# A change to a kernel

A Trainium2 kernel in Tile for eight cores. Each change is traced through the code before it is run; then its result is given, and at the end why.

## The inputs

From the reference program:

~~~python
kernel_name = 'mk_macaron_d2_jaxref_r8_10a10f'
~~~

The reference program's inputs, by name, type and shape, before any split over the cores:

~~~text
L0_attn_x: bfloat16 [8, 256, 128]
L0_attn_gamma: bfloat16 [128]
L0_attn_beta: bfloat16 [128]
L0_attn_W_in: bfloat16 [128, 256]
L0_attn_conv_w: bfloat16 [3, 1, 128]
L0_attn_conv_b: bfloat16 [128]
L0_attn_W_xp: bfloat16 [128, 64]
L0_attn_W_Bg: bfloat16 [128, 16]
L0_attn_W_Cg: bfloat16 [128, 16]
L0_attn_W_dt: bfloat16 [64, 128]
L0_attn_b_dt: bfloat16 [128]
L0_attn_W_Bp: bfloat16 [16, 128]
L0_attn_W_Cp: bfloat16 [16, 128]
L0_attn_A: bfloat16 [128]
L0_attn_D_skip: bfloat16 [128]
L0_attn_W_out: bfloat16 [128, 128]
L0_ffn_Wr1: bfloat16 [128, 32]
L0_ffn_br1: bfloat16 [32]
L0_ffn_Wr2: bfloat16 [32, 8]
L0_ffn_br2: bfloat16 [8]
L0_ffn_Ws1: bfloat16 [128, 512]
L0_ffn_bs1: bfloat16 [512]
L0_ffn_Ws2: bfloat16 [512, 128]
L0_ffn_bs2: bfloat16 [128]
L0_ffn_We1: bfloat16 [8, 128, 512]
L0_ffn_be1: bfloat16 [8, 512]
L0_ffn_We2: bfloat16 [8, 512, 128]
L0_ffn_be2: bfloat16 [8, 128]
L1_attn_splat_positions: bfloat16 [64, 128]
L1_attn_splat_log_scales: bfloat16 [64]
L1_attn_splat_amplitudes: bfloat16 [64]
L1_attn_Wv: bfloat16 [128, 128]
L1_attn_Wo: bfloat16 [128, 128]
L1_ffn_W_r: bfloat16 [128, 128]
L1_ffn_W_k: bfloat16 [128, 128]
L1_ffn_W_v: bfloat16 [128, 128]
L1_ffn_mu_r: bfloat16 [128]
L1_ffn_mu_k: bfloat16 [128]
~~~

## The kernel

This version passes the check below.

~~~python
import math
import concourse.bass as bass
import concourse.tile as tile
from concourse import mybir
F32 = mybir.dt.float32
BF16 = mybir.dt.bfloat16
F16 = mybir.dt.float16
U32 = mybir.dt.uint32
ALU = mybir.AluOpType
ACT = mybir.ActivationFunctionType
AX = mybir.AxisListType
E = mybir.EngineType
LNEXP = "natural_log_exp_and_others"
SILU = "silu_and_others"
def input_shard_spec():
    return {"L0_attn_x": (("core_a", "core_b", "hbm"), None, None)}
def kernel(tc, ins, outs):
    nc = tc.nc
    V, S, G, T, SP = nc.vector, nc.scalar, nc.gpsimd, nc.tensor, nc.sync
    with (
        tc.tile_pool(name="sb", bufs=1) as sb,
        tc.tile_pool(name="hp", bufs=5) as hp,
        tc.tile_pool(name="wk", bufs=2) as wk,
        tc.tile_pool(name="ps", bufs=1, space=bass.MemoryType.PSUM) as ps,
        tc.manual_schedule(engines={E.Activation, E.SP, E.DVE, E.PE, E.Pool}),
    ):
        def st(shape, dt, name):
            return sb.tile(shape, dt, name=name)
        def big():
            return ps.tile([128, 4, 256], F32, name="psA", tag="A", bufs=2)
        def mid(shape=(128, 2, 256), dt=F32):
            return ps.tile(list(shape), dt, name="psB", tag="B", bufs=2)
        def pst(tag, shape, dt=F32):
            return ps.tile(shape, dt, name="ps" + tag, tag=tag, bufs=2)
        def row(n):
            return ins[n].rearrange("(o i) -> o i", o=1)
        xb = st([128, 2, 128], BF16, "xb")
        SP.dma_start(out=xb[:], in_=ins["L0_attn_x"][0].rearrange("(p j) d -> p j d", j=2))
        S.preload_act_table_set(LNEXP)
        vecs = st([8, 128], BF16, "vecs")
        vnames = ("L0_attn_gamma", "L0_attn_beta", "L0_attn_conv_b", "L0_attn_b_dt", "L0_attn_A", "L0_attn_D_skip",
                  "L1_ffn_mu_r", "L1_ffn_mu_k")
        w1raw = st([128, 9, 512], BF16, "w1raw")
        w2 = st([128, 9, 512], BF16, "w2")
        bc = st([128, 9, 512], BF16, "bc")
        wr1 = st([128, 32], BF16, "wr1")
        wr1bc = st([128, 32], BF16, "wr1bc")
        def load_w1(a, b):
            src = ins["L0_ffn_Ws1"].rearrange("(o d) i -> d o i", o=1) if a == 8 else \
                ins["L0_ffn_We1"][a:b].rearrange("e d i -> d e i")
            SP.dma_start(out=w1raw[:, a:b, :], in_=src)
        def load_w2(a, b):
            src = ins["L0_ffn_Ws2"].rearrange("(p c) n -> p (c n)", c=4) if a == 8 else \
                ins["L0_ffn_We2"][a:b].rearrange("e (p c) n -> p e (c n)", c=4)
            SP.dma_start(out=w2[:, 8, :] if a == 8 else w2[:, a:b, :], in_=src)
        def load_bc(a, b):
            if a == 8:
                SP.dma_start(out=bc[:, 8, :], in_=ins["L0_ffn_Ws1"][127:128, :].partition_broadcast(128))
                return
            SP.dma_start(out=bc[:, a:b, :],
                         in_=ins["L0_ffn_We1"][a:b, 127:128, :].rearrange("e o i -> (o e) i").partition_broadcast(128))
        NB = 2
        load_w1(0, 1)
        load_w1(1, 3)
        SP.dma_start(out=wr1[:], in_=ins["L0_ffn_Wr1"][:, :])
        SP.dma_start(out=wr1bc[:], in_=ins["L0_ffn_Wr1"][127:128, :].partition_broadcast(128))
        load_bc(2, 4)
        load_w1(3, 4)
        load_w2(0, 2)
        load_w1(4, 6)
        load_bc(4, 6)
        load_w2(2, 4)
        load_w1(6, 8)
        load_bc(6, 8)
        load_w2(4, 6)
        load_w1(8, 9)
        load_bc(8, 9)
        load_w2(6, 8)
        load_w2(8, 9)
        w_in = st([128, 256], BF16, "w_in")
        SP.dma_start(out=w_in[:], in_=ins["L0_attn_W_in"][:, :])
        cwb = st([128, 3, 128], BF16, "cwb")
        SP.dma_start(out=cwb[:], in_=ins["L0_attn_conv_w"].rearrange("k o d -> (o k) d").partition_broadcast(128))
        w_out = st([128, 128], BF16, "w_out")
        SP.dma_start(out=w_out[:], in_=ins["L0_attn_W_out"][:, :])
        for i in (0, 1, 2, 3, 6, 7):
            SP.dma_start(out=vecs[i:i + 1, :], in_=row(vnames[i]))
        lw = st([128, 5, 128], BF16, "lw")
        lnames = ("L1_ffn_W_r", "L1_ffn_W_k", "L1_ffn_W_v", "L1_attn_Wv", "L1_attn_Wo")
        for i in range(4):
            SP.dma_start(out=lw[:, i, :], in_=ins[lnames[i]][:, :])
        spl = st([64, 128], BF16, "spl")
        SP.dma_start(out=spl[:], in_=ins["L1_attn_splat_positions"][:, :])
        SP.dma_start(out=lw[:, 4, :], in_=ins[lnames[4]][:, :])
        load_bc(0, 2)
        wz = st([128, 512], BF16, "wz")
        V.memset(wz[:], 0.0)
        w1z = st([128, 512], F16, "w1z")
        V.memset(w1z[:], 0.0)
        def warm(n):
            p = mid((128, 512))
            for _ in range(n):
                T.matmul(p[:], wz[:, 0:128], wz[:], start=True, stop=True)
        warm(8)
        eps1 = st([128, 2], F32, "eps1")
        V.memset(eps1[:, 0:1], 1e-5)
        V.memset(eps1[:, 1:2], 1e-10)
        xnT_F = [st([128, 256], F16, f"xnTF{i}") for i in range(2)]
        rh = [st([128, 256], F32, f"rh{i}") for i in range(2)]
        wgs = [st([128, 2, 128], F32, f"wg{i}") for i in range(2)]
        wgTs = [st([128, 2, 128], F16, f"wgT{i}") for i in range(2)]
        wr1d = st([128, 128], F16, "wr1d")
        wr2 = st([128, 8], F32, "wr2")
        V.memset(wr1d[:], 0.0)
        V.memset(wr2[:], 0.0)
        def zero_pad(eng, i):
            eng.memset(rh[i][:], 0.0)
            eng.memset(rh[i][32:33, :], 1.0)
            eng.memset(xnT_F[i][96:128, :], 1.0)
            eng.memset(wgs[i][:], 0.0)
            eng.memset(wgs[i][:, :, 8:9], 0.5)
        zero_pad(V, 0)
        iota = st([128, 2, 8], F32, "iota")
        for e in range(8):
            V.memset(iota[:, :, e:e + 1], float(e))
        def eye(dt, name):
            t = st([128, 128], dt, name)
            G.memset(t[:], 0.0)
            G.affine_select(out=t[:], in_=t[:], compare_op=ALU.not_equal, fill=1.0, base=0,
                            pattern=[[-1, 128]], channel_multiplier=1)
            return t
        idh = eye(F16, "idh")
        b1c = st([128, 4], F32, "b1c")
        G.dma_start(out=b1c[:], in_=ins["L0_ffn_be1"][0].rearrange("(p c) -> p c", c=4))
        G.dma_start(out=w1z[127:128, :], in_=ins["L0_ffn_be1"][1:2, :])
        G.dma_start(out=wr1d[127:128, 0:32], in_=row("L0_ffn_br1"))
        G.dma_start(out=wr2[0:32, :], in_=ins["L0_ffn_Wr2"][:, :])
        G.dma_start(out=wr2[32:33, :], in_=row("L0_ffn_br2"))
        w1 = st([128, 9, 512], F16, "w1")
        G.dma_start(out=w1[127:128, 0:8, :], in_=ins["L0_ffn_be1"].rearrange("(o e) i -> o e i", o=1))
        G.dma_start(out=w1[127:128, 8, :], in_=row("L0_ffn_bs1"))
        idf = eye(F32, "idf")
        wcat = st([128, 112], BF16, "wcat")
        G.dma_start(out=wcat[:, 0:64], in_=ins["L0_attn_W_xp"][:, :])
        G.dma_start(out=wcat[:, 64:80], in_=ins["L0_attn_W_Bg"][:, :])
        G.dma_start(out=wcat[:, 96:112], in_=ins["L0_attn_W_Cg"][:, :])
        wup = st([112, 128], BF16, "wup")
        G.dma_start(out=wup[0:64, :], in_=ins["L0_attn_W_dt"][:, :])
        G.dma_start(out=wup[64:80, :], in_=ins["L0_attn_W_Bp"][:, :])
        G.dma_start(out=wup[96:112, :], in_=ins["L0_attn_W_Cp"][:, :])
        b2 = st([9, 128], F16, "b2")
        G.dma_start(out=b2[0:8, :], in_=ins["L0_ffn_be2"][:, :])
        G.dma_start(out=b2[8:9, :], in_=row("L0_ffn_bs2"))
        b2d = st([128, 128], F16, "b2d")
        G.memset(b2d[:], 0.0)
        G.memset(wgTs[0][:], 0.0)
        G.tensor_tensor(w1[0:127, 8, :], w1raw[0:127, 8, :], bc[0:127, 8, :], ALU.subtract)
        G.tensor_scalar(b2d[0:9, :], b2[:], 2.0, None, ALU.mult)
        idb = st([128, 128], BF16, "idb")
        G.tensor_copy(idb[:], idf[:])
        for i in (4, 5):
            G.dma_start(out=vecs[i:i + 1, :], in_=row(vnames[i]))
        winf = st([128, 128], F32, "winf")
        wconv = st([128, 3, 128], F32, "wconv")
        for k in range(3):
            G.tensor_tensor(wconv[:, k, :], w_in[:, 0:128], cwb[:, k, :], ALU.mult)
        G.tensor_copy(winf[:], w_in[:, 128:256])
        woutf = st([128, 128], F32, "woutf")
        G.tensor_copy(woutf[:], w_out[:])
        xT = st([128, 258], F32, "AxT")
        G.memset(xT[:, 0:1], 0.0)
        G.memset(xT[:, 257:258], 0.0)
        la = st([64, 2], F32, "la")
        for i, n in enumerate(("L1_attn_splat_log_scales", "L1_attn_splat_amplitudes")):
            G.dma_start(out=la[:, i:i + 1], in_=ins[n].rearrange("(p o) -> p o", o=1))
        ones = st([128, 128], F32, "ones")
        G.memset(ones[:], 1.0)
        onesh = st([128, 64], F16, "onesh")
        G.memset(onesh[:], 1.0)
        G.memset(wgTs[1][:], 0.0)
        zero_pad(G, 1)
        ge = st([128, 2, 128], BF16, "ge")
        G.memset(ge[:], 0.0)
        a2 = st([128, 1], F32, "a2")
        G.memset(a2[:], 0.0)
        cm = {}
        for n in "KL":
            cm[n] = st([128, 257], F16, n + "xh")
            G.memset(cm[n][:, 0:1], 0.0)
        Kxt = st([128, 257], F32, "Kxt")
        G.memset(Kxt[:, 0:1], 0.0)
        v1 = st([128, 2, 129], BF16, "v1")
        G.memset(v1[:, :, 128:129], 1.0)
        def pair(shape, dt, name):
            return [st(shape, dt, f"{name}{j}") for j in range(2)]
        def stats(x, name):
            mv = pair([128, 2], F32, name + "mv")
            bs = [wk.tile([128, 6], F32, name="bs", tag="bs") for _ in range(2)]
            for j in range(2):
                V.bn_stats(bs[j][:], x[:, j, :])
            for j in range(2):
                V.bn_aggr(mv[j][:], bs[j][:])
            return mv
        def rstd_of(mv, name, a=1.0, which=0):
            l, r = pair([128, 1], F32, name + "ln"), pair([128, 1], F32, name + "rs")
            for j in range(2):
                S.activation(l[j][:], mv[j][:, 1:2], ACT.Ln, bias=eps1[:, which:which + 1], scale=a)
            for j in range(2):
                S.activation(r[j][:], l[j][:], ACT.Exp, scale=-0.5)
            return r, l
        def normalize(x, mv, r, dt, name):
            xn = pair([128, 128], dt, name + "xn")
            for j in range(2):
                V.tensor_scalar(xn[j][:], x[:, j, :], mv[j][:, 0:1], r[j][:], ALU.subtract, ALU.mult)
            return xn
        def transpose2(xn, dt, tag="B"):
            p = [pst(tag, [128, 128], dt) for _ in range(2)]
            for j in range(2):
                T.transpose(p[j][:], xn[j][:], (idh if dt == F16 else idf)[:])
            return p
        def tview(ap):
            return ap.rearrange("q (p j) -> q j p", j=2)
        def derive_w1(e):
            V.tensor_tensor(w1[0:127, e, :], w1raw[0:127, e, :], bc[0:127, e, :], ALU.subtract)
        def moe(x, idx, first, steps, fill, prep=None):
            nm = f"F{idx}"
            mv = stats(x, nm)
            r, _ = rstd_of(mv, nm)
            S.preload_act_table_set(SILU)
            fill()
            xn = normalize(x, mv, r, F16, nm)
            if first:
                V.tensor_tensor(wr1d[0:127, 0:32], wr1[0:127, :], wr1bc[0:127, :], ALU.subtract)
            p = transpose2(xn, F16)
            xnT = xnT_F[idx]
            if first:
                xnP = st([128, 256], F16, nm + "xnP")
                for j in range(2):
                    V.tensor_copy(xnP[:, j * 128:(j + 1) * 128], p[j][:])
            for j in range(2):
                V.tensor_copy(xnT[0:127, j * 128:(j + 1) * 128], p[j][0:127])
            pr = mid((128, 256))
            lg = st([128, 2, 8], F32, nm + "lg")
            m8 = st([128, 2, 8], F32, nm + "m8")
            i8 = st([128, 2, 8], U32, nm + "i8")
            dd = st([128, 2, 8], F32, nm + "dd")
            ex = st([128, 2, 8], F32, nm + "ex")
            dn = st([128, 2, 8], F32, nm + "dn")
            sm = st([128, 2], F32, nm + "sm")
            q = st([128, 2], F32, nm + "q")
            sel = st([128, 2, 2, 8], F32, nm + "sel")
            sel2 = st([128, 2, 2, 8], F32, nm + "sel2")
            wg = wgs[idx]
            def router1():
                T.matmul(pr[:], wr1d[:], xnT[:], start=True, stop=True)
                if first:
                    V.tensor_scalar(rh[idx][0:32, :], pr[0:32, :], 0.0, None, ALU.max)
                else:
                    S.activation(rh[idx][0:32, :], pr[0:32, :], ACT.Relu)
            def router2():
                pl = mid((128, 2, 8))
                for j in range(2):
                    T.matmul(pl[:, j, :], rh[idx][:, j * 128:(j + 1) * 128], wr2[:], start=True, stop=True)
                V.tensor_copy(lg[:], pl[:])
                for j in range(2):
                    V.max(m8[:, j, :], lg[:, j, :])
                V.tensor_tensor(dd[:], m8[:], m8[:, :, 0:1].broadcast_to([128, 2, 8]), ALU.subtract)
            def tanh1():
                S.activation(ex[:], dd[:], ACT.Tanh, scale=0.5)
            def gates():
                i8f = st([128, 2, 2], F32, nm + "i8f")
                for j in range(2):
                    V.max_index(i8[:, j, :], m8[:, j, :], lg[:, j, :])
                V.tensor_scalar(dn[:], ex[:], -1.0, 1.0, ALU.mult, ALU.add)
                V.tensor_copy(i8f[:], i8[:, :, 0:2])
                V.reciprocal(dn[:], dn[:])
                V.tensor_tensor(sel[:, 0, :, :], iota[:], i8f[:, :, 0:1].broadcast_to([128, 2, 8]), ALU.is_equal)
                V.scalar_tensor_tensor(ex[:], ex[:], 1.0, dn[:], ALU.add, ALU.mult)
                V.tensor_tensor(sel[:, 1, :, :], iota[:], i8f[:, :, 1:2].broadcast_to([128, 2, 8]), ALU.is_equal)
                V.reduce_sum(sm[:], ex[:], axis=AX.X)
                V.tensor_tensor(sel2[:, 0, :, :], sel[:, 0, :, :], sel[:, 1, :, :], ALU.add)
                V.reciprocal(sm[:], sm[:])
                V.tensor_tensor(sel2[:, 1, :, :], sel[:, 0, :, :], sel[:, 1, :, :], ALU.subtract)
                V.scalar_tensor_tensor(q[:], ex[:, :, 1], 1.0, sm[:], ALU.subtract, ALU.mult)
                V.tensor_scalar(sel2[:], sel2[:], 0.25, None, ALU.mult)
            def gates_final():
                S.activation(q[:], q[:], ACT.Tanh, scale=-0.25)
                for j in range(2):
                    V.scalar_tensor_tensor(wg[:, j, 0:8], sel2[:, 1, j, :], q[:, j:j + 1], sel2[:, 0, j, :],
                                           ALU.mult, ALU.add)
            acc = st([128, 2, 128], F32, nm + "acc")
            wgT = wgTs[idx]
            hh, pas = {}, {}
            def layer1(e):
                raw = first and e < NB
                w, xs = (w1raw, xnP) if raw else (w1, xnT)
                if raw and e == 0:
                    pa = pas[e] = [t[:, i, :] for t in [pst("Y", [128, 2, 256]) for _ in range(2)] for i in range(2)]
                else:
                    pas[e] = big()
                    pa = [pas[e][:, c, :] for c in range(4)]
                for c in range(4) if raw and e == 0 else (0, 2, 1, 3):
                    lw_ = w[:, e, :].rearrange("q (p c) -> q c p", c=4)[:, c, :]
                    T.matmul(pa[c], lw_, xs[:], start=True, stop=not (raw and e == 1))
                    if raw and e == 1 and c in (2, 3):
                        for b in (c - 2, c):
                            T.matmul(pa[b], w1z.rearrange("q (p c) -> q c p", c=4)[:, b, :], xnT[:],
                                     start=False, stop=True)
            def silu(e):
                pa = pas[e]
                h = hh[e] = hp.tile([128, 4, 256], F16, name="h", tag="h")
                if first and e == 0:
                    for c in range(4):
                        S.activation(h[:, c, :], pa[c], ACT.Silu, bias=b1c[:, c:c + 1])
                elif e == 8:
                    for j in range(2):
                        S.activation(h[:, :, j * 128:(j + 1) * 128], pa[:, :, j * 128:(j + 1) * 128], ACT.Silu)
                else:
                    S.activation(h[:], pa[:], ACT.Silu)
            pys = {}
            def layer2(e):
                h = hh[e]
                if e == 8:
                    py = [pst(t, [128, 128])[:] for t in "YB"]
                else:
                    pt = pst("YYBB"[e % 4], [128, 2, 128])
                    py = [pt[:, j, :] for j in range(2)]
                pys[e] = py
                for j in range(2):
                    if e == 8:
                        T.matmul(py[j], wgT[:, j, :], b2d[:], start=True, stop=False)
                    for c in range(4):
                        T.matmul(py[j], h[:, c, j * 128:(j + 1) * 128], w2[:, e, c * 128:(c + 1) * 128],
                                 start=(c == 0 and e < 8), stop=(c == 3))
            def accum(e):
                for j in range(2):
                    V.scalar_tensor_tensor(acc[:, j, :], pys[e][j], 0.5 if e == 8 else wg[:, j, e:e + 1],
                                           (x if e == 0 else acc)[:, j, :], ALU.mult, ALU.add)
            def gates_t():
                pw = mid((128, 2, 128))
                for j in range(2):
                    T.transpose(pw[:, j, :], wg[:, j, :], idf[:])
                S.copy(wgT[0:9], pw[0:9])
            for step in steps.split():
                k, a = step.rstrip("0123456789"), step[len(step.rstrip("0123456789")):]
                a = [int(a)] if a else []
                {"L": layer1, "S": silu,
                 "M": layer2, "A": accum, "D": derive_w1, "Ra": router1, "Rb": router2, "Ta": tanh1,
                 "G": gates, "Tb": gates_final, "Wt": gates_t, "P": prep}[k](*a)
            S.preload_act_table_set(LNEXP)
            return acc
        wcatT = st([112, 128], BF16, "wcatT")
        wdbc = st([128, 3, 128], F32, "wdbc")
        PT = []
        def prep_transposes():
            PT.append(pst("A", [128, 136], BF16))
            pt = PT[0]
            T.transpose(pt[0:80, 0:128], wcat[:, 0:80], idb[:])
            T.transpose(pt[96:112, 0:128], wcat[:, 96:112], idb[:])
            T.transpose(pt[:, 128:136], vecs[0:8, :], idb[0:8, 0:8])
        x1 = moe(xb, 0, True, """
            L0 S0 D2 Ra L1 S1 D3 Rb Ta D4 L2 S2 G M0 L3 S3 D5 Tb M1 L4 S4 D6 A0 M2 L5 S5 A1 M3 L6 D7 A2 S6
            M4 L7 A3 S7 Wt M5 L8 A4 S8 A5 M6 A6 M7 A7 M8 A8 P""", lambda: None, prep_transposes)
        vt = st([128, 8], F32, "vt")
        gamma, beta, convb, bdt, Acol, Dcol, mur, muk = [vt[:, i:i + 1] for i in range(8)]
        lwT = st([128, 4, 128], BF16, "lwT")
        mu1 = st([128, 2], F32, "mu1")
        qc = st([64, 1], F32, "qc")
        pm2 = st([128, 64], F16, "pm2")
        pT = st([128, 64], F32, "pT")
        pT2 = st([128, 64], F32, "pT2")
        wvo = st([128, 128], F16, "wvo")
        qd = st([64, 64], F32, "qd")
        qb = st([128, 64], F32, "qb")
        wr_f = st([128, 2, 128], F32, "wr_f")
        wr_h = st([128, 2, 128], F16, "wr_h")
        wk_h = st([128, 2, 128], F16, "wk_h")
        wv_q = st([128, 128], BF16, "wv_q")
        pt = PT[0]
        S.copy(wcatT[0:80, :], pt[0:80, 0:128])
        S.copy(wcatT[96:112, :], pt[96:112, 0:128])
        S.copy(vt[:], pt[:, 128:136])
        mv = stats(x1, "A")
        r2, _ = rstd_of(mv, "A2", 1.0 + 1e-5, 1)
        pt2 = pst("A", [128, 640], BF16)
        for i in range(4):
            T.transpose(pt2[:, i * 128:128 + i * 128], lw[:, i, :], idb[:])
        T.transpose(pt2[:, 512:576], spl[:], idb[0:64, 0:64])
        warm(1)
        for i, (a, b) in enumerate(((0, 64), (64, 80), (96, 112))):
            pm = pst("BBY"[i], [128, 128])
            T.matmul(pm[:], wcatT[a:b, :], wup[a:b, :], start=True, stop=True)
            if i < 2:
                V.tensor_copy(wdbc[:, i, :], pm[:])
        warm(3)
        r, _ = rstd_of(mv, "A")
        S.activation(qc[:], la[:, 0:1], ACT.Exp, scale=-2.0)
        S.preload_act_table_set(SILU)
        xn = normalize(x1, mv, r2, F32, "A")
        V.tensor_copy(wdbc[:, 2, :], pm[:])
        p = transpose2(xn, F32)
        warm(2)
        xTv = tview(xT[:, 1:257])
        for j in range(2):
            V.tensor_scalar(xTv[:, j, :], p[j][:], gamma, beta, ALU.mult, ALU.add)
        H = [slice(0, 128), slice(128, 256)]
        pz = pst("Y", [128, 256])
        T.matmul(pz[:], winf[:], xT[:, 1:257], start=True, stop=True)
        px = [pst("A", [128, 128]), pst("Y", [128, 128])]
        for h in range(2):
            for k in range(3):
                T.matmul(px[h][:], wconv[:, k, :], xT[:, h * 128 + k:h * 128 + k + 128], start=(k == 0), stop=(k == 2))
        S.copy(lwT[:], pt2[:, 0:512].rearrange("q (i f) -> q i f", i=4))
        sz = st([128, 256], F32, "sz")
        S.activation(sz[:], pz[:], ACT.Silu)
        xa = [st([128, 128], F32, f"xa{h}") for h in range(2)]
        for h in range(2):
            S.activation(xa[h][:], px[h][:], ACT.Silu, bias=convb)
        S.preload_act_table_set(LNEXP)
        xg = st([128, 256], F32, "xg")
        for h in range(2):
            G.tensor_scalar(xg[:, H[h]], xa[h][:], Dcol, None, ALU.mult)
            G.tensor_tensor(xg[:, H[h]], xg[:, H[h]], sz[:, H[h]], ALU.mult)
        base = st([128, 2, 128], F32, "Abase")
        nm_, r1 = pair([128, 1], F32, "Anm"), pair([128, 1], F32, "Ar1")
        for j in range(2):
            V.scalar_tensor_tensor(nm_[j][:], mv[j][:, 0:1], -1.0, r[j][:], ALU.mult, ALU.mult)
            V.tensor_scalar(r1[j][:], r[j][:], 1.0, None, ALU.add)
        V.tensor_scalar(pm2[:], pt2[:, 512:576], -2.0, None, ALU.mult)
        V.tensor_copy(pT[:], pt2[:, 512:576])
        for j in range(2):
            V.tensor_scalar(base[:, j, :], x1[:, j, :], r1[j][:], nm_[j][:], ALU.mult, ALU.add)
        V.tensor_scalar(qc[:], qc[:], -0.5, None, ALU.mult)
        V.tensor_scalar(mu1[:], vt[:, 6:8], -1.0, 1.0, ALU.mult, ALU.add)
        V.tensor_scalar(qd[:], idf[0:64, 0:64], qc[:], None, ALU.mult)
        V.tensor_tensor(a2[0:64, :], la[:, 1:2], la[:, 1:2], ALU.mult)
        G.tensor_scalar(wr_f[:, 0, :], lwT[:, 0, :], mur, None, ALU.mult)
        G.tensor_scalar(wr_f[:, 1, :], lwT[:, 0, :], mu1[:, 0:1], None, ALU.mult)
        G.tensor_copy(wr_h[:], wr_f[:])
        G.tensor_scalar(wk_h[:, 0, :], lwT[:, 1, :], muk, None, ALU.mult)
        G.tensor_scalar(wk_h[:, 1, :], lwT[:, 1, :], mu1[:, 1:2], None, ALU.mult)
        G.tensor_scalar(wv_q[:], lwT[:, 2, :], 0.25, None, ALU.mult)
        G.tensor_tensor(pT2[:], pT[:], pT[:], ALU.mult)
        G.tensor_scalar(pT2[:], pT2[:], 1.0, None, ALU.add)
        def proj(i, tags):
            o = [pst(t, [128, 128]) for t in tags]
            for h in range(2):
                T.matmul(o[h][:], wdbc[:, i, :], xa[h][:], start=True, stop=True)
            return o
        def halves(n):
            return [st([128, 128], F32, f"{n}{h}") for h in range(2)]
        pdt = proj(0, "BB")
        pB = proj(1, "AA")
        pC = proj(2, "YY")
        ab, dl, dA, u, cs = [halves(n) for n in ("ab", "dl", "dA", "u", "cs")]
        hs = st([128, 256], F32, "hs")
        for h in range(2):
            V.tensor_scalar(ab[h][:], pdt[h][:], bdt, 40.0, ALU.add, ALU.min)
        for h in range(2):
            S.activation(ab[h][:], ab[h][:], ACT.Exp)
            S.activation(ab[h][:], ab[h][:], ACT.Ln, bias=1.0)
        for h in range(2):
            V.tensor_tensor(u[h][:], pB[h][:], xa[h][:], ALU.mult)
        for h in range(2):
            V.tensor_tensor(cs[h][:], pC[h][:], sz[:, H[h]], ALU.mult)
            V.scalar_tensor_tensor(dl[h][:], pdt[h][:], bdt, ab[h][:], ALU.add, ALU.max)
            S.activation(dA[h][:], dl[h][:], ACT.Exp, scale=Acol)
            if h == 0:
                V.tensor_tensor(u[0][:], u[0][:], dl[0][:], ALU.mult)
        pmv = pst("B", [128, 256])
        T.matmul(pmv[:, 0:64], ones[0:64, :], qd[:], start=True, stop=True)
        T.matmul(pmv[:, 128:256], lwT[:, 3, :], lw[:, 4, :], start=True, stop=True)
        po = [pst(t, [128, 128]) for t in "AA"]
        for j in range(2):
            T.matmul(po[j][:], tview(xg[:])[:, j, :], woutf[:], start=True, stop=False)
        S.copy(wvo[:], pmv[:, 128:256])
        S.copy(qb[:], pmv[:, 0:64])
        hg = st([128, 256], F32, "hg")
        V.tensor_tensor_scan(hs[:, H[0]], dA[0][:], u[0][:], 0.0, ALU.mult, ALU.add)
        V.tensor_tensor(u[1][:], u[1][:], dl[1][:], ALU.mult)
        V.tensor_tensor_scan(hs[:, H[1]], dA[1][:], u[1][:], hs[:, 127:128], ALU.mult, ALU.add)
        for h in range(2):
            V.tensor_tensor(hg[:, H[h]], hs[:, H[h]], cs[h][:], ALU.mult)
        for j in range(2):
            T.matmul(po[j][:], tview(hg[:])[:, j, :], woutf[:], start=False, stop=True)
        x2 = st([128, 2, 128], F32, "x2")
        for j in range(2):
            V.tensor_tensor(x2[:, j, :], base[:, j, :], po[j][:], ALU.add)
        warm(7)
        def fill2():
            for e in range(NB):
                derive_w1(e)
        x3 = moe(x2, 1, False, """
            Ra L0 S0 Rb L1 Ta S1 G L2 S2 M0 Tb L3 S3 M1 A0 L4 S4 M2 A1 L5 S5 M3 A2 L6 S6 M4 A3 Wt L7 S7 M5 A4 L8 S8
            M6 A5 M7 A6 A7 M8 A8""", fill2)
        def cmix(x, nm, fine, out_dt):
            mv = stats(x, nm)
            r, _ = rstd_of(mv, nm)
            if not fine:
                S.preload_act_table_set(SILU)
            warm(6 if fine else 4)
            dt = F32 if fine else F16
            xn = normalize(x, mv, r, dt, nm)
            xh = cm[nm]
            xt, wr = (Kxt, wr_f) if fine else (xh, wr_h)
            for j in range(2):
                for tag, dst, ev in (("B", xh, V.tensor_copy), ("Y", xt, S.copy))[:2 if fine else 1]:
                    p = pst(tag, [128, 128], dt)
                    T.transpose(p[:], xn[j][:], (idf if fine else idh)[:])
                    ev(tview(dst[:, 1:257])[:, j, :], p[:])
            if fine:
                S.preload_act_table_set(SILU)
            pk = pst("A", [128, 256])
            T.matmul(pk[:], wk_h[:, 0, :], xh[:, 1:257], start=True, stop=False)
            T.matmul(pk[:], wk_h[:, 1, :], xh[:, 0:256], start=False, stop=True)
            rk = st([128, 256], F16, nm + "rk")
            V.tensor_scalar(rk[:], pk[:], 0.0, None, ALU.max)
            ka = st([128, 256], F16, nm + "ka")
            V.tensor_tensor(ka[:], rk[:], rk[:], ALU.mult)
            th = pair([128, 128], F32, nm + "th")
            for j in range(2):
                pr = pst("AY"[j], [128, 128])
                T.matmul(pr[:], tview(xt[:, 1:257])[:, j, :], wr[:, 0, :], start=True, stop=False)
                T.matmul(pr[:], tview(xt[:, 0:256])[:, j, :], wr[:, 1, :], start=False, stop=True)
                S.activation(th[j][:], pr[:], ACT.Tanh, scale=0.5)
            if fine:
                S.preload_act_table_set(LNEXP)
            y = st([128, 2, 128], out_dt, nm + "y")
            pv = [pst("B", [128, 128]) for _ in range(2)]
            for j in range(2):
                T.matmul(pv[j][:], tview(ka[:])[:, j, :], wv_q[:], start=True, stop=True)
            for j in range(2):
                V.scalar_tensor_tensor(th[j][:], th[j][:], 1.0, pv[j][:], ALU.add, ALU.mult)
            for j in range(2):
                V.tensor_tensor(y[:, j, :], th[j][:], x[:, j, :], ALU.add)
            return y
        x4 = cmix(x3, "K", True, F32)
        pg = [pst("A", [128, 64]) for _ in range(2)]
        for j in range(2):
            T.matmul(pg[j][:], ones[:], pT2[:], start=True, stop=False)
        warm(6)
        mv = stats(x4, "Gs")
        r, l = rstd_of(mv, "Gs")
        xn = normalize(x4, mv, r, F16, "Gs")
        x2n = pair([128, 1], F32, "x2n")
        dg = pair([128, 128], F16, "dg")
        for j in range(2):
            S.activation(x2n[j][:], l[j][:], ACT.Exp, scale=-1.0)
        for j in range(2):
            V.tensor_scalar(dg[j][:], idh[:], x2n[j][:], -128.0 * 1e-5, ALU.mult, ALU.mult)
        p = transpose2(xn, F16)
        xh = st([128, 256], F16, "Gxh")
        for j in range(2):
            V.tensor_copy(xh[:, j * 128:(j + 1) * 128], p[j][:])
        for j in range(2):
            T.matmul(pg[j][:], dg[j][:], onesh[:], start=False, stop=False)
        for j in range(2):
            T.matmul(pg[j][:], xh[:, j * 128:(j + 1) * 128], pm2[:], start=False, stop=True)
        pvv = pst("B", [128, 2, 128])
        for j in range(2):
            T.matmul(pvv[:, j, :], xh[:, j * 128:(j + 1) * 128], wvo[:], start=True, stop=True)
        ga = st([128, 2, 64], F32, "ga")
        for j in range(2):
            V.scalar_tensor_tensor(ga[:, j, :], pg[j][:], 0.0, qb[:], ALU.max, ALU.mult)
        S.activation(ge[:, :, 0:64], ga[:], ACT.Exp)
        V.tensor_copy(v1[:, :, 0:128], pvv[:])
        pgT = [pst("Y", [128, 128], BF16) for _ in range(2)]
        geT = pair([128, 128], BF16, "geT")
        for j in range(2):
            T.transpose(pgT[j][:], ge[:, j, :], idb[:])
        for j in range(2):
            S.copy(geT[j][:], pgT[j][:])
        pM = pst("B", [128, 129])
        for j in range(2):
            T.matmul(pM[:], ge[:, j, :], v1[:, j, :], start=(j == 0), stop=(j == 1))
        Mb = st([128, 129], BF16, "Mb")
        V.tensor_scalar(Mb[:], pM[:], a2[:], None, ALU.mult)
        pO = pst("A", [128, 2, 129])
        for j in range(2):
            T.matmul(pO[:, j, :], geT[j][:], Mb[:], start=True, stop=True)
        warm(3)
        rd = st([128, 2], F32, "rd")
        V.tensor_scalar(rd[:], pO[:, :, 128], 1e-8, None, ALU.add)
        V.reciprocal(rd[:], rd[:])
        x5 = st([128, 2, 128], F32, "x5")
        for j in range(2):
            V.scalar_tensor_tensor(x5[:, j, :], pO[:, j, 0:128], rd[:, j:j + 1], x4[:, j, :], ALU.mult, ALU.add)
        y = cmix(x5, "L", False, BF16)
        every = st([128, 8, 256], BF16, "every")
        yf = y[:].rearrange("p j d -> p (j d)")
        out = outs[0].rearrange("r (p j) d -> p r (j d)", j=2)
        cuts = [slice(i * 32, i * 32 + 32) for i in range(4)]
        with tc.collective(replica_groups=[list(range(8))], shared_outs=[every[:]], sems=4) as cc:
            for q, sem in zip(cuts, cc.sems):
                cc.remote_dma_broadcast_einops(every[q], yf[q], remote_sem=sem, repeat="R p f -> S p R f")
            for q, sem in zip(cuts, cc.sems):
                cc.wait_inc(sem, 16, acquire=[every[q]])
        for q, eng in zip(cuts, (SP, SP, SP, SP)):
            eng.dma_start(out=out[q], in_=every[q])
~~~

## The check

Each version is built for the chip and then run in the instruction-level simulator with its race detector on. The run must end, and the outputs must be finite and agree with the reference within bounds. A version can fail by a data race, a semaphore race, a deadlock, NaN or inf, wrong values, a read of memory that it has not written, or a refusal by the build. The simulator fills memory that was never written with NaN and refuses most reads of bytes that still belong to an earlier tile. Tile gives a tile its slot at its first write; tiles of one tag take their slots in the order in which the code first writes them, while other ready work may be reordered; a deadlock over slots is found when the kernel is built. The race detector takes semaphore waits and drains, with what follows from them, as order. Queue order serves between TensorE's matmuls and transposes, except in the row-tile case below; on another engine it does not order a compute instruction's write after an earlier compute instruction's read, whatever the distance. It also counts as data races, when nothing orders them, two engines on one PSUM bank and 32-partition quadrant, reads included; two matmuls from different row tiles of one tiling mode into one bank and quadrant; and two Pool instructions in which different Q7 cores both read or both write the same 16 partitions, the cores being counted from each operand's start partition. A wait on an engine's compute instruction covers its earlier compute instructions. Most reads of SBUF or PSUM bytes last written under another tensor's name are refused, padding included.

## Change 1, to the kernel above

~~~diff
--- before.py
+++ after.py
@@ -160,13 +160,15 @@
         G.tensor_copy(idb[:], idf[:])
         for i in (4, 5):
             G.dma_start(out=vecs[i:i + 1, :], in_=row(vnames[i]))
-        winf = st([128, 128], F32, "winf")
+        winf = st([128, 128], F16, "winf")
         wconv = st([128, 3, 128], F32, "wconv")
         for k in range(3):
             G.tensor_tensor(wconv[:, k, :], w_in[:, 0:128], cwb[:, k, :], ALU.mult)
         G.tensor_copy(winf[:], w_in[:, 128:256])
         woutf = st([128, 128], F32, "woutf")
         G.tensor_copy(woutf[:], w_out[:])
+        wouth = st([128, 128], F16, "wouth")
+        G.tensor_copy(wouth[:], w_out[:])
         xT = st([128, 258], F32, "AxT")
         G.memset(xT[:, 0:1], 0.0)
         G.memset(xT[:, 257:258], 0.0)
@@ -385,37 +387,36 @@
         pt2 = pst("A", [128, 640], BF16)
         for i in range(4):
             T.transpose(pt2[:, i * 128:128 + i * 128], lw[:, i, :], idb[:])
-        T.transpose(pt2[:, 512:576], spl[:], idb[0:64, 0:64])
-        warm(1)
+        pm = pst("Y", [128, 3, 128])
         for i, (a, b) in enumerate(((0, 64), (64, 80), (96, 112))):
-            pm = pst("BBY"[i], [128, 128])
-            T.matmul(pm[:], wcatT[a:b, :], wup[a:b, :], start=True, stop=True)
-            if i < 2:
-                V.tensor_copy(wdbc[:, i, :], pm[:])
+            T.matmul(pm[:, i, :], wcatT[a:b, :], wup[a:b, :], start=True, stop=True)
         warm(3)
         r, _ = rstd_of(mv, "A")
         S.activation(qc[:], la[:, 0:1], ACT.Exp, scale=-2.0)
         S.preload_act_table_set(SILU)
         xn = normalize(x1, mv, r2, F32, "A")
-        V.tensor_copy(wdbc[:, 2, :], pm[:])
         p = transpose2(xn, F32)
+        T.transpose(pt2[:, 512:576], spl[:], idb[0:64, 0:64])
         warm(2)
         xTv = tview(xT[:, 1:257])
         for j in range(2):
             V.tensor_scalar(xTv[:, j, :], p[j][:], gamma, beta, ALU.mult, ALU.add)
+        V.tensor_copy(wdbc[:], pm[:])
+        xTh = st([128, 256], F16, "xTh")
+        G.tensor_copy(xTh[:], xT[:, 1:257])
         H = [slice(0, 128), slice(128, 256)]
-        pz = pst("Y", [128, 256])
-        T.matmul(pz[:], winf[:], xT[:, 1:257], start=True, stop=True)
         px = [pst("A", [128, 128]), pst("Y", [128, 128])]
         for h in range(2):
             for k in range(3):
                 T.matmul(px[h][:], wconv[:, k, :], xT[:, h * 128 + k:h * 128 + k + 128], start=(k == 0), stop=(k == 2))
+        pz = pst("Y", [128, 256])
+        T.matmul(pz[:], winf[:], xTh[:], start=True, stop=True)
         S.copy(lwT[:], pt2[:, 0:512].rearrange("q (i f) -> q i f", i=4))
         sz = st([128, 256], F32, "sz")
+        xa = [st([128, 128], F32, f"xa{h}") for h in range(2)]
+        for h in range(2):
+            S.activation(xa[h][:], px[h][:], ACT.Silu, bias=convb)
         S.activation(sz[:], pz[:], ACT.Silu)
-        xa = [st([128, 128], F32, f"xa{h}") for h in range(2)]
-        for h in range(2):
-            S.activation(xa[h][:], px[h][:], ACT.Silu, bias=convb)
         S.preload_act_table_set(LNEXP)
         xg = st([128, 256], F32, "xg")
         for h in range(2):
@@ -452,21 +453,22 @@
         pdt = proj(0, "BB")
         pB = proj(1, "AA")
         pC = proj(2, "YY")
-        ab, dl, dA, u, cs = [halves(n) for n in ("ab", "dl", "dA", "u", "cs")]
+        ab, vv, dl, dA, u, cs = [halves(n) for n in ("ab", "vv", "dl", "dA", "u", "cs")]
         hs = st([128, 256], F32, "hs")
         for h in range(2):
-            V.tensor_scalar(ab[h][:], pdt[h][:], bdt, 40.0, ALU.add, ALU.min)
-        for h in range(2):
-            S.activation(ab[h][:], ab[h][:], ACT.Exp)
+            S.activation(ab[h][:], pdt[h][:], ACT.Exp, bias=bdt)
+        for h in range(2):
             S.activation(ab[h][:], ab[h][:], ACT.Ln, bias=1.0)
         for h in range(2):
             V.tensor_tensor(u[h][:], pB[h][:], xa[h][:], ALU.mult)
         for h in range(2):
             V.tensor_tensor(cs[h][:], pC[h][:], sz[:, H[h]], ALU.mult)
-            V.scalar_tensor_tensor(dl[h][:], pdt[h][:], bdt, ab[h][:], ALU.add, ALU.max)
+        for h in range(2):
+            V.tensor_scalar(vv[h][:], pdt[h][:], bdt, None, ALU.add)
+        for h in range(2):
+            V.scalar_tensor_tensor(dl[h][:], ab[h][:], 31.0, vv[h][:], ALU.min, ALU.max)
             S.activation(dA[h][:], dl[h][:], ACT.Exp, scale=Acol)
-            if h == 0:
-                V.tensor_tensor(u[0][:], u[0][:], dl[0][:], ALU.mult)
+            V.tensor_tensor(u[h][:], u[h][:], dl[h][:], ALU.mult)
         pmv = pst("B", [128, 256])
         T.matmul(pmv[:, 0:64], ones[0:64, :], qd[:], start=True, stop=True)
         T.matmul(pmv[:, 128:256], lwT[:, 3, :], lw[:, 4, :], start=True, stop=True)
@@ -475,14 +477,13 @@
             T.matmul(po[j][:], tview(xg[:])[:, j, :], woutf[:], start=True, stop=False)
         S.copy(wvo[:], pmv[:, 128:256])
         S.copy(qb[:], pmv[:, 0:64])
-        hg = st([128, 256], F32, "hg")
+        hg = st([128, 256], F16, "hg")
         V.tensor_tensor_scan(hs[:, H[0]], dA[0][:], u[0][:], 0.0, ALU.mult, ALU.add)
-        V.tensor_tensor(u[1][:], u[1][:], dl[1][:], ALU.mult)
         V.tensor_tensor_scan(hs[:, H[1]], dA[1][:], u[1][:], hs[:, 127:128], ALU.mult, ALU.add)
         for h in range(2):
             V.tensor_tensor(hg[:, H[h]], hs[:, H[h]], cs[h][:], ALU.mult)
         for j in range(2):
-            T.matmul(po[j][:], tview(hg[:])[:, j, :], woutf[:], start=False, stop=True)
+            T.matmul(po[j][:], tview(hg[:])[:, j, :], wouth[:], start=False, stop=True)
         x2 = st([128, 2, 128], F32, "x2")
         for j in range(2):
             V.tensor_tensor(x2[:, j, :], base[:, j, :], po[j][:], ALU.add)
~~~

### Trace

1. The diff in order.
 - `winf` goes from F32 to F16, and a new F16 `wouth` is copied from `w_out` on Pool.
 - The `spl` transpose into `pt2[:, 512:576]` moves below `transpose2`, and one `warm(1)` goes.
 - The three products `wcatT[a:b].T @ wup[a:b]` move from tiles of tags "BBY" to one tile `pm = pst("Y", [128, 3, 128])`. The three copies to `wdbc` become one, after the `xTv` writes.
 - A new `xTh` [128,256] F16 is copied on Pool. `pz` (tag Y) moves after the `px` matmuls and reads `xTh`, and the two Silu groups on ScalarE swap.
 - A new pair `vv` appears. The softplus runs Exp with `bias=bdt` straight from PSUM, and the bound moves to `ALU.min` with 31.0.
 - `hg` becomes F16 and the last `po` matmuls use `wouth`.

2. `winf`, `wouth`: does anything read them before a write? `G.tensor_copy(winf[:], w_in[:, 128:256])` and `G.tensor_copy(wouth[:], w_out[:])` fill them whole, from SBUF, on Pool, long before the matmuls. Both sources are DMA-loaded. Closed by those two lines. SBUF growth is about 1 KiB per partition net (wouth +256, xTh +512, vv +1024, winf −256, hg −512), which is small.

3. The moved `spl` transpose. `pt2` has 640 BF16 columns, 1280 bytes, so one bank. Its readers are `S.copy(lwT[:], pt2[:, 0:512]...)`, `V.tensor_scalar(pm2[:], pt2[:, 512:576]...)` and `V.tensor_copy(pT[:], ...)`, all later in the code than the transpose, so the write still comes before each read. The first four transposes use `lw`, 128 rows, while this one uses 64 rows at partition 0. The sizes of their row tiles differ, so they are not two row tiles of one mode. No accumulation lives in that bank, so cleared bits do no harm.

4. The new `pm` tile. Its size is 3 × 128 × 4 = 1536 bytes, inside one 2048-byte bank. The loop by hand:
 - i=0: a=0, b=64; K=64 at partition 0; output `pm[:, 0, :]`, bytes 0–511, 128 partitions.
 - i=1: a=64, b=80; K=16 at partition 64; output bytes 512–1023, 128 partitions.
 - i=2: a=96, b=112; K=16 at partition 96; output bytes 1024–1535, 128 partitions.
 
 First question: does `start=True` three times in one bank lose data? Each group is a single matmul, and the flag clears bits, not data. Nothing later accumulates onto an earlier column, so the values survive that.

5. Second question on the same tile: from which row tiles do these matmuls write? A K of 16 sits in a 32-row tile. For i=1 that is the row tile at 64, and for i=2 the one at 96. Both have M=128, so both have one tiling mode: 32 rows by the full 128 columns. Each writes all four quadrants of the same bank. The Trainium skill's PSUM page states that different row tiles cannot access one bank at the same time and that software must keep them apart; it reports error 1004 or wrong sums for a row-tile pair in one bank and quadrant. The TensorE page describes tiles of distinct row groups running concurrently. Disjoint columns give no protection, since the hazard goes by bank and quadrant.

6. Could something order i=2 behind the completion of i=1? Inputs for i=1 are `wcatT[64:80]`, from `S.copy(wcatT[0:80, :], ...)`, and `wup[64:80]`. Inputs for i=2 are `wcatT[96:112]`, from the second `S.copy`, and `wup[96:112]`, a Pool-issued DMA. Waits on ScalarE and on that DMA say nothing about a matmul's end. No line between the two makes another engine read `pm`: the loop body is now one `T.matmul`. The removed `if i < 2: V.tensor_copy(wdbc[:, i, :], pm[:])` read a separate tile each trip, and the old tiles came from `"BBY"[i]`, so i=1 (tag B) and i=2 (tag Y) had different banks. Within one tile Tile leaves two TensorE instructions to queue order, and the check says queue order does not serve across row tiles. The pair stays unordered. The i=0 matmul uses a 64-row tile, another mode, so it is not needed for the finding.

7. Remaining Y slots: `pm`, `px[1]`, `pz`. With two buffers `pz` needs the slot of `pm`, whose only reader is `V.tensor_copy(wdbc[:], pm[:])`. That copy sits on VectorE behind the two `xTv` writes, which need only `p` and `vt`; neither needs `pz`. The slot does come free, with no cycle. In tag B, `warm(2)` needs the slot of `p[0]`, freed by the first `xTv` write, which depends on an earlier transpose and on `vt`.

8. `xTh`: `G.tensor_copy(xTh[:], xT[:, 1:257])` reads columns 1 to 256. VectorE writes those through `xTv` for j=0 and j=1, and Tile sees both writes. Pool touches SBUF only, so the operand is legal. `wdbc` is whole before `proj`, since one copy fills all 384 columns.

9. Softplus: `S.activation(ab[h][:], pdt[h][:], ACT.Exp, bias=bdt)` has a [128,1] F32 bias and a PSUM input, both legal for ScalarE. Could the missing clamp at 40 give inf? Only for an argument near 88 or more, whose presence in the inputs cannot be read from the code; afterwards `ALU.min` with 31.0 bounds the log and `ALU.max` with `vv` restores large values. Reads of `pdt` by ScalarE then VectorE share a bank, a dependency that Tile's bank tracking serializes. `u[h]` is multiplied by `dl[h]` before each scan.

10. `po` opens with F32 operands and closes with F16 ones, both K=128, accumulating in F32 PSUM. Precision loss in `hg` is about 2^-11 relative, which does not look decisive.

11. Weighing: most places close, by the lines named. The pair i=1 and i=2 in step 5 is independent of values and of slot choice: two 32-row tiles at 64 and 96, one bank, all quadrants, nothing between them. It is met on every schedule and stands ahead of the possible overflow of step 9. The forecast is a data race reported on the `pm` bank.

Verdict before the run: it fails with a data race (chance of passing: 5 in 100).

### Result

The version failed with a data race.

~~~text
concourse.bass_interp.WorkerRaceCondition: Worker process crashed during simulation: 1 (exit code 1), 2 (exit code 1), 3 (exit code 1), 4 (exit code 1), 5 (exit code 1), 6 (exit code 1), 7 (exit code 1), 8 (exit code 1)
Worker 1 raised bass_rust.PsumBankConflict: PSUM bank conflict (core 0): PE WRITE(psY_574) and the earlier PE WRITE(psY_574) both use PSUM bank 3, partitions 0-31, and nothing orders them: the earlier instruction is PE instruction #272 and engine PE is only synchronized with PE instructions through #260. PSUM collision: two Tensor Engine matmuls from different row tiles (stationary operands at SBUF partitions 64 and 96, tiling mode 32x128) write the same PSUM bank quadrant (partitions 0-127 and 0-127) without ordering. The PE array runs different row tiles of one tiling mode concurrently; on t [cut]
Prior Instruction I-576 :  PE Matmult wait:S[DMASW3_88]>=32 out=[dt.float32@psY_574_set+128:[[384, 128], [1, 128]]] in=[dt.bfloat16@wup_220_set+8192:[[128, 16], [1, 128]], dt.bfloat16@wcatT_274_set+8192:[[128, 16], [1, 128]]] start_tensor_calc=True stop_tensor_calc=True tile_size=(32, 128) tile_position=(64, 0) ldweights=False  layer=timed_kernel
Current Instruction I-577 :  PE Matmult wait:S[DMASW4_88]>=32 out=[dt.float32@psY_574_set+256:[[384, 128], [1, 128]]] in=[dt.bfloat16@wup_220_set+12288:[[128, 16], [1, 128]], dt.bfloat16@wcatT_274_set+12288:[[128, 16], [1, 128]]] start_tensor_calc=True stop_tensor_calc=True tile_size=(32, 128) tile_position=(96, 0) ldweights=False  layer=timed_kernel
Prior Instruction Traceback:
File "kernel.py", line 392, in kernel
T.matmul(pm[:, i, :], wcatT[a:b, :], wup[a:b, :], start=True, stop=True)
~~~

## Trying a fix

Steps 5 and 6 found this. Prior I-576 is i=1, position (64, 0), output offset 128; current I-577 is i=2, position (96, 0), offset 256. Both write psY_574 in bank 3 with tile size (32, 128). The repair must give them separate banks.

~~~diff
--- before.py
+++ after.py
@@ -388,7 +388,8 @@
         for i in range(4):
             T.transpose(pt2[:, i * 128:128 + i * 128], lw[:, i, :], idb[:])
-        pm = pst("Y", [128, 3, 128])
+        pm = pst("Y", [128, 2, 128])
+        pc = pst("Y", [128, 128])
         for i, (a, b) in enumerate(((0, 64), (64, 80), (96, 112))):
-            T.matmul(pm[:, i, :], wcatT[a:b, :], wup[a:b, :], start=True, stop=True)
+            T.matmul(pm[:, i, :] if i < 2 else pc[:], wcatT[a:b, :], wup[a:b, :], start=True, stop=True)
         warm(3)
         r, _ = rstd_of(mv, "A")
@@ -402,5 +403,6 @@
         for j in range(2):
             V.tensor_scalar(xTv[:, j, :], p[j][:], gamma, beta, ALU.mult, ALU.add)
-        V.tensor_copy(wdbc[:], pm[:])
+        V.tensor_copy(wdbc[:, 0:2, :], pm[:])
+        V.tensor_copy(wdbc[:, 2, :], pc[:])
         xTh = st([128, 256], F16, "xTh")
         G.tensor_copy(xTh[:], xT[:, 1:257])
~~~

The row tiles at 64 and 96 now write two live Y tiles, hence two banks. Tag Y has exactly two slots: `pc` follows the expert-8 tile, freed by `accum(8)`, and `px[1]` and `pz` take the slots of `pm` and `pc`, freed by two copies that need neither. No cycle arises and SBUF does not grow. The remaining risk is a hidden fault, mainly the unclamped Exp or F16 accuracy. Chance of passing: 87 in 100.

The patched version passed the check.

The run confirms that the split of `pm` and `pc` removes the race, that the Y slots come free, and that nothing it hid shows in the simulator; the patched version was not run on a chip. It cures the fault, since the row tiles at 64 and 96 no longer share a bank. The sentence above that the repair must give them separate banks is too strict: an ordering between the two matmuls other than the TensorE queue would also serve. It gives up the single three-product tile and the single copy to `wdbc`. No run tested the Exp and F16 lines alone.

## Why change 1 failed

Different row tiles of one tiling mode may not write one bank and quadrant unordered. The rule is in the check and on the Trainium skill's PSUM page. Before the change `"BBY"[i]` gave i=1 and i=2 tiles of tags B and Y, and two live tiles never share a bank. A chip is exposed too: error 1004 was measured at four or more fp32 columns per matmul, and here there are 128.

The trace in hindsight. Steps 4 to 6 decided it, and they hold.

Step 9 left open whether Exp without the earlier bound at 40 could overflow. The patched version keeps those lines unchanged, so its pass shows that they spoil no output for the test's inputs in the simulator. The same pass covers the F16 `hg` and `wouth` of step 10. On the slot order of step 7: the patched version has `pc` as a further Y tile, so `pz` takes the slot of `pc` and `px[1]` that of `pm`, and the build found no deadlock.

To carry over. When several matmuls with short contractions at different start partitions are gathered into one PSUM tile, work out each one's row tile and mode: two row tiles of one mode in one bank and quadrant need an ordering other than the TensorE queue, even on disjoint columns.
